# A change to a kernel

A Trainium2 kernel in raw Bass for eight cores. Each change is traced through the code before it is run; then its result is given, and at the end why.

## The inputs

From the reference program:

~~~python
kernel_name = 'mk_metaformer_d1_conv_nhwc384_1a5eb8'
_drawn_inputs = setup_inputs
def setup_inputs(seed: int = 0):
    np.random.seed(seed)
    _w = jnp.asarray
    def _rec_inputs():
        import jax
        import jax.numpy as jnp
        _gk = jax.random.key(seed)
        x = -0.0005963 + 1.001 * jax.random.normal(jax.random.fold_in(_gk, 1), (8, 32, 32, 384), jnp.float32)
        return x
    x = _rec_inputs()
    def _L0_conv_setup():
        import jax, jax.numpy as jnp
        import numpy as np
        B, H, W, DIM = (8, 32, 32, 384)
        HEAD_DIM = 32
        NUM_HEADS = DIM // HEAD_DIM
        ATTN_DIM = NUM_HEADS * HEAD_DIM
        GP_NUM = 20
        key = jax.random.key(seed)
        k1, k2, k3, k4 = jax.random.split(key, 4)
        x = jax.random.normal(k1, (B, H, W, DIM), dtype=jnp.float32)
        W_qkv = jax.random.normal(k2, (DIM, 3 * ATTN_DIM), dtype=jnp.float32) * DIM ** (-0.5)
        gp_w = jax.random.normal(k3, (GP_NUM, DIM), dtype=jnp.float32) * DIM ** (-0.5)
        t_param = jnp.ones((1,), dtype=jnp.float32)
        W_proj = jax.random.normal(k4, (ATTN_DIM, DIM), dtype=jnp.float32) * ATTN_DIM ** (-0.5)
        return {'x': x, 'W_qkv': W_qkv, 'gp_w': gp_w, 't_param': t_param, 'W_proj': W_proj}
    _L0_conv_all = _L0_conv_setup()
    _L0_conv_in = {k: v for k, v in _L0_conv_all.items() if k in ('W_qkv', 'gp_w', 't_param', 'W_proj', )}
    del _L0_conv_all
    def _L0_ffn_setup():
        import jax, jax.numpy as jnp
        import numpy as np
        D_MODEL = 384
        D_FF = 1536
        key = jax.random.key(seed)
        k_x, k1, k2, k3, k4 = jax.random.split(key, 5)
        std = 0.02
        return {'x': jax.random.normal(k_x, (16, 2048, D_MODEL), dtype=jnp.float32), 'c_fc_1': std * jax.random.normal(k1, (1536, 32), dtype=jnp.float32), 'c_fc_2': std * jax.random.normal(k2, (1, 12), dtype=jnp.float32), 'c_proj_1': std * jax.random.normal(k3, (32, 1536), dtype=jnp.float32), 'c_proj_2': std * jax.random.normal(k4, (12, 1), dtype=jnp.float32)}
    _L0_ffn_all = _L0_ffn_setup()
    _L0_ffn_in = {k: v for k, v in _L0_ffn_all.items() if k in ('c_fc_1', 'c_fc_2', 'c_proj_1', 'c_proj_2', )}
    del _L0_ffn_all
    return {
        "x": x,
        "L0_conv_W_qkv": _L0_conv_in["W_qkv"],
        "L0_conv_gp_w": _L0_conv_in["gp_w"],
        "L0_conv_t_param": _L0_conv_in["t_param"],
        "L0_conv_W_proj": _L0_conv_in["W_proj"],
        "L0_ffn_c_fc_1": _L0_ffn_in["c_fc_1"],
        "L0_ffn_c_fc_2": _L0_ffn_in["c_fc_2"],
        "L0_ffn_c_proj_1": _L0_ffn_in["c_proj_1"],
        "L0_ffn_c_proj_2": _L0_ffn_in["c_proj_2"],
    }
def setup_inputs(seed=0):
    import zlib
    import numpy as np
    out = dict(_drawn_inputs(seed))
    spreads = {}
    factors = {'L0_conv_gp_w': 8.0,
     'L0_ffn_c_fc_1': 8.0,
     'L0_ffn_c_fc_2': 8.0,
     'L0_ffn_c_proj_1': 8.0,
     'L0_ffn_c_proj_2': 8.0}
    for name, (base, spread) in spreads.items():
        noise = np.random.default_rng([zlib.crc32(name.encode()), seed]).standard_normal(out[name].shape)
        drawn = base * np.exp(spread * noise) if base else spread * noise
        out[name] = jnp.asarray(drawn.astype(out[name].dtype))
    for name, factor in factors.items():
        out[name] = (out[name] * factor).astype(out[name].dtype)
    return out
~~~

## The kernel

This version passes the check below. Parts that the changes do not touch are left out, as marked.

~~~python
from contextlib import ExitStack
import concourse.bass as bass
from concourse import mybir
F32 = mybir.dt.float32
F32R = mybir.dt.float32r
ALU = mybir.AluOpType
ACT = mybir.ActivationFunctionType
X = mybir.AxisListType.X
P = 128
CORES = 8
TOK, DIM = 1024, 384
HEAD_DIM, GP_NUM, FF = 32, 20, 1536
HEADS = DIM // HEAD_DIM
HG = P // HEAD_DIM
GROUPS = HEADS // HG
KC = DIM // P
TT = TOK // P
CH = 512
NC = TOK // CH
KRON = 32
KIN = DIM // KRON
FB = FF // P
NT = HG * TT
SCALE = float(HEAD_DIM) ** -0.5
SPLIT = 3 * HEAD_DIM
AUG = SPLIT + 2
TILES = HEADS * TT
LAG = 13
AV_LAG = 3
RING, COPIES, VALUES, G_SLOTS = 6, 3, 4, 2
AV_PARTS = P // HEAD_DIM
AV_W = TOK // AV_PARTS
PIECES = 4
PIECE = TOK // PIECES
S_BANK, ST_BANK, GG_BANK, AV_BANK, SIDE_BANK = 0, 2, 4, 6, 7
CHUNK = 2
# ... lines 37 to 44 stand in the diff
LOGIT_BANKS = (SIDE_BANK, AV_BANK)
DIRECT = 3
def over(first, steps, pieces=6):
# ... lines 48 to 54 stand in the diff
    ("q", 2, 1, over(42, 4)), ("k", 2, 0, over(46, 3)), ("lse", 5, 0, (49,)),
    ("k", 2, 1, over(50, 4)), ("logit", 2, 0, (54,)), ("logit", 2, 1, (56,)), ("lse", 6, 0, (57,)),
    ("v", 2, 0, over(58, 6)), ("g", 2, 0, (64,)), ("lse", 7, 0, (65,)), ("g", 2, 1, (66,)),
    ("v", 2, 1, over(67, 6)), ("lse", 8, 0, (73,)),
# ... lines 59 to 70 stand in the diff
def s_at(step):
    return [s for s in range(TILES) if (max(s - 2, 0) if s <= FILL else s - 1) == step]
def st_bank(j):
    return ST_BANK if j <= DRAIN else (ST_BANK, GG_BANK, S_BANK)[(j - 1 - DRAIN) % 3]
def gg_bank(j):
    return GG_BANK if j <= DRAIN else (GG_BANK, S_BANK, ST_BANK)[(j - DRAIN) % 3]
def side_turn(what, g, part):
# ... lines 78 to 83 stand in the diff
    return sum(side_bank(n) == side_bank(turn) for n in range(turn))
def side_done(what, g, part):
    return SIDE[side_turn(what, g, part)][3][-1] + 1
def split_step(what, g, piece):
    return max(side_done(what, g, piece // 2) + 1 + piece % 2, SPLIT_FROM.get((what, g), 0) + piece)
# ... lines 89 to 95 stand in the diff
        def sb(name, shape, dt=F32):
            return ctx.enter_context(nc.sbuf_tensor(name, shape, dt))
# ... lines 98 to 115 stand in the diff
        x_var, x_rstd = sb("x_var", [P, TT]), sb("x_rstd", [P, TT])
# ... lines 117 to 123 stand in the diff
        g_hi, g_lo = sb("g_hi", [P, TOK], F32R), sb("g_lo", [P, TOK], F32R)
        q_st = sb("q_st", [AUG, HG, TOK], F32R)
# ... lines 126 to 131 left out
        neg_s = sb("neg_s", [P, COPIES, TOK])
# ... lines 133 to 138 left out
        o_s = sb("o_s", [P, 2, AV_W])
        attn_flat = attn[:, :, :].rearrange("p r n -> p (r n)")
# ... lines 141 to 157 stand in the diff
            sem("x_stat"), sem("x_var_ok"), sem("x_rstd_ok"), sem("xn_ok"), sem("xt_mm"), sem("xt_ok"))
        qk0_mm, qk0_hi, qk0_lo, q0_whole = sem("qk0_mm"), sem("qk0_hi"), sem("qk0_lo"), sem("q0_whole")
        logit0_mm, logit0_ok, g0_hi = sem("logit0_mm"), sem("logit0_ok"), sem("g0_hi")
        side_mm, side_free, alt_free = sem("side_mm"), sem("side_free"), sem("alt_free")
        split_hi, q_split, k_split, g_split = sem("split_hi"), sem("q_split"), sem("k_split"), sem("g_split")
        stacked = [sem(f"stacked{h}") for h in range(HG)]
        g_stacked = [sem(f"g_stacked{h}") for h in range(G_SLOTS)]
        g_exp, g_rec, g_ok = sem("g_exp"), sem("g_rec"), sem("g_ok")
        s_mm, s_max, s_exp, s_log, lse_ok, lse_hi_ok = (
            sem("s_mm"), sem("s_max"), sem("s_exp"), sem("s_log"), sem("lse_ok"), sem("lse_hi_ok"))
        lse_in = [sem(f"lse_in{h}") for h in range(HG)]
        st_mm, st_exp, gg_mm, a_ok = sem("st_mm"), sem("st_exp"), sem("gg_mm"), sem("a_ok")
# ... lines 170 to 181 stand in the diff
            engine.wait_ge(side_mm, side_turn(what, g, part) + 1)
        def wait_taken(engine, what, g, part):
            turn = side_turn(what, g, part)
            engine.wait_ge(freed(turn), turns_before(turn) + 1)
# ... lines 186 to 188 left out
            return [item[:3] for item in SIDE if item[3][-1] + 1 == s]
        block = ctx.enter_context(nc.Block())
# ... lines 191 to 203 stand in the diff
                    sp.dma_start(dst[HEAD_DIM * r:HEAD_DIM * (r + 1), slot, :].bitcast(F32),
                                 parts[r][rows, :].bitcast(F32)).then_inc(signal, 16)
            def rows_of(hd):
                return slice(HEAD_DIM * (hd % HG), HEAD_DIM * (hd % HG + 1))
# ... lines 208 to 227 left out
            def load_lse(hd):
                for r, part in enumerate((lse_hi, lse_lo)):
                    if r == 0:
                        sp.wait_ge(lse_hi_ok, hd + 1)
                    else:
                        wait_taken(sp, "lse", hd, 0)
                    sp.dma_start(q_st[SPLIT + r:SPLIT + r + 1, hd % HG, :].bitcast(F32).rearrange("o (t n) -> o t n", n=P),
# ... lines 235 to 243 stand in the diff
            stack_q(0, (2,))
            sp.wait_ge(qk0_hi, 2 * NC)
            stack_k(0, (0, 2))
            sp.wait_ge(qk0_lo, 2 * NC)
# ... lines 248 to 251 left out
            jobs = []
            for hd in range(HEADS):
                g = hd // HG
                if g > 0:
                    passed = TT * (hd - HG) + TT + LAG
                    jobs.append((max(split_step("q", g, PIECES - 1) + 1, passed), restack_q, hd))
                    jobs.append((max(split_step("k", g, PIECES - 1) + 1, passed + 0.1), restack_k, hd))
# ... lines 259 to 277 stand in the diff
            pool.memset(minus_half[:, :], -0.5).then_inc(pool_step, 1)
            pool.memset(eps1[:, :], 1e-6).then_inc(pool_step, 1)
            pool.memset(ident[:, :], 0.0).then_inc(pool_step, 1)
# ... lines 281 to 286 left out
            for t in range(TT):
                pool.wait_ge(x_stat, t + 1)
                pool.tensor_tensor(x_var[:, t:t + 1], x_stats_s[:, t, 7:8], eps1[:, :], ALU.add).then_inc(x_var_ok, 1)
                pool.wait_ge(x_var_ok, t + 1)
                pool.tensor_tensor(x_rstd[:, t:t + 1], x_var[:, t:t + 1], minus_half[:, :],
                                   ALU.pow).then_inc(x_rstd_ok, 1)
# ... lines 293 to 299 stand in the diff
                rows_r = slice(KRON * r, KRON * (r + 1))
                pool.tensor_tensor(fc1_s[rows_r, :], attn_flat[rows_r, TT * DIM:TT * DIM + FF],
                                   fc1_s[rows_r, :].bitcast(F32), ALU.subtract).then_inc(fc1_ok, 1)
# ... lines 303 to 305 left out
            def split(whole, hi, lo, piece, done):
                cols = slice(piece * PIECE, (piece + 1) * PIECE)
# ... lines 308 to 313 left out
            def split_piece(what, g, piece):
                if piece % 2 == 0:
                    wait_taken(pool, what, g, piece // 2)
                if piece == 0 and g > 0:
                    if what == "g":
                        for slot in range(G_SLOTS):
                            pool.wait_ge(g_stacked[slot], 6 * 16 * (HG // G_SLOTS) * g)
# ... lines 321 to 323 left out
                if what == "q":
                    split(q_src, q_hi, q_lo, piece, q_split)
                elif what == "k":
# ... lines 327 to 332 stand in the diff
                    cols = slice(TT * hd, TT * (hd + 1))
                    pool.wait_ge(s_log, hd + 1)
                    pool.tensor_tensor(neg_lse[:, cols], neg_max[:, cols], log_sum[:, cols],
                                       ALU.subtract).then_inc(lse_ok, 1)
                j = s - LAG
                if 0 <= j < TILES:
# ... lines 339 to 348 left out
                    first = m * P + h * HEAD_DIM
                    pool.tensor_tensor(vc[:, j % VALUES, :], v_s[:, g % 2, first:first + HEAD_DIM],
                                       crec[:, j:j + 1].broadcast_to([P, HEAD_DIM]), ALU.mult).then_inc(vc_ok, 1)
                if s in GW_NORM:
                    g = GW_NORM.index(s)
                    pool.wait_ge(g_rec, g + 1)
                    pool.tensor_tensor(gw[:, :, 0:GP_NUM], gw[:, :, 0:GP_NUM],
                                       grec[:, :].unsqueeze(2).broadcast_to([P, NT, GP_NUM]), ALU.mult).then_inc(g_ok, 1)
                    if g == 0:
# ... lines 358 to 385 stand in the diff
            act.dma_start(wqkv[:, :, DIM:DIM + P], w_qkv[:, :, DIM:DIM + P]).then_inc(qk0_in, 16)
            act.dma_start(gpb[:, :, :], gp_blocks).then_inc(gp_in, 16)
# ... lines 388 to 415 left out
            def side(what, g, part):
# ... lines 417 to 420 left out
                turn = side_turn(what, g, part)
                side_ps, done = ps[:, side_bank(turn), :], freed(turn)
# ... lines 423 to 430 left out
                elif what == "v":
                    if part == 0 and g >= 2:
                        act.wait_ge(vc_ok, NT * (g - 1))
                    act.copy(v_s[:, g % 2, half], side_ps).then_inc(done, 1)
                elif what == "g" and g == 0:
                    act.copy(g_hi[:, half], side_ps).then_inc(g0_hi, 1)
                elif what == "g":
# ... lines 438 to 451 stand in the diff
                act.activation(log_sum[:, cols], row_sum[:, cols], ACT.Ln).then_inc(s_log, 1)
            def exp_products(j):
# ... lines 454 to 460 left out
            for s in range(STEPS):
# ... lines 462 to 484 left out
                if s in GW_EXP:
                    g = GW_EXP.index(s)
                    if g == 0:
                        act.wait_ge(logit0_ok, NC)
                        act.wait_ge(t_dve, 4)
                    else:
                        for part in range(NC):
# ... lines 492 to 504 stand in the diff
                    act.wait_ge(p_mm, (q - HIDDEN) // 2 + 1)
# ... lines 506 to 521 stand in the diff
                    take_mlp(TAKE_MLP.index(q))
            take_mlp(CHUNKS - 1)
        @block.tensor
        def _(pe):
            pe.wait_ge(ident_ok, 1)
            def transpose_x(t):
                pe.wait_ge(xn_ok, t + 1)
                for k in range(KC):
                    mm = pe.transpose(ps[:, t, k * P:(k + 1) * P], xn[:, t, k * P:(k + 1) * P], ident[:, :])
                mm.then_inc(xt_mm, 1)
            def qk0(n, first, tiles):
# ... lines 533 to 535 left out
                tok, col, at = slice(first * P, (first + tiles) * P), (n % 2) * DIM, first * P % CH
                for k in range(KC):
                    mm = pe.matmul(ps[:, n, at:at + tiles * P], wqkv[:, k, col:col + P], xn_t[:, k, tok],
# ... lines 539 to 576 left out
            def side(turn, what, g, part, piece, pieces):
# ... lines 578 to 593 left out
                elif what == "v":
                    if turn == side_turn("v", 0, 0) and piece == 0:
                        pe.wait_ge(qkv_in, 16 * 2)
                    for n in range(4 * KC * piece // pieces, 4 * KC * (piece + 1) // pieces):
                        i, k = divmod(n, KC)
                        t = 4 * part + i
                        mm = pe.matmul(side_ps[:, i * P:(i + 1) * P], xn_t[:, k, t * P:(t + 1) * P],
                                       wqkv[:, k, 2 * DIM + g * P:2 * DIM + (g + 1) * P],
                                       start=(k == 0), stop=(k == KC - 1))
                elif what == "logit":
                    if part == 0:
                        wait_taken(pe, "q", g, 1)
                    mm = logits(g, part, SIDE_BANK)
                elif what == "g":
                    if part == 0:
                        pe.wait_ge(g_ok, g + 1)
                    for i in range(4):
                        t = 4 * part + i
                        mm = pe.transpose(side_ps[:, i * P:(i + 1) * P],
# ... lines 613 to 625 stand in the diff
                if piece == pieces - 1:
                    mm.then_inc(side_mm, 1)
            def scores(s):
                hd, t = divmod(s, TT)
                g, h = divmod(hd, HG)
                if s < DIRECT:
                    for c in range(NC):
                        if s == 1 or s == 2 and c == 1:
                            mm = direct_scores(s, c)
# ... lines 635 to 680 left out
            def weigh_values(j):
# ... lines 682 to 687 left out
                for c in range(AV_PARTS):
                    mm = pe.matmul(ps[HEAD_DIM * c:HEAD_DIM * (c + 1), AV_BANK, 0:AV_W], vc[:, j % VALUES, :],
                                   attn[:, j % RING, c * AV_W:(c + 1) * AV_W], start=(m == 0), stop=(m == TT - 1))
                mm.then_inc(av_mm, 1)
            for s in range(STEPS):
# ... lines 693 to 701 left out
                for turn, (what, g, part, at) in enumerate(SIDE):
                    for piece, its_step in enumerate(at):
                        if its_step == s:
                            side(turn, what, g, part, piece, len(at))
# ... lines 706 to 735 stand in the diff
                    f = 2 * n + i
                    mm = pe.matmul(ps[:, H_BANKS[q % len(H_BANKS)], i * CW:(i + 1) * CW], fc1_s[:, f * P:(f + 1) * P],
                                   z_s[:, c, :], start=True, stop=True)
                mm.then_inc(h_mm, 1)
            def mlp_out(r):
                c, n = divmod(r, KC)
                pe.wait_ge(h_ok, 2 * r + 2)
                if n == 0 and c > 0:
                    pe.wait_ge(p_ev, c)
                for i in range(4):
                    pair, half = 2 * r + i // 2, i % 2
                    mm = pe.matmul(ps[KRON * i:KRON * (i + 1), P_BANK, 0:CW], p1_s[:, 4 * n + i, :],
                                   hidden_s[:, pair % HIDDEN, half * CW:(half + 1) * CW], start=(n == 0), stop=(n == KC - 1))
# ... lines 749 to 790 stand in the diff
            def mark(ins):
                steps[0] += 1
                ins.then_inc(dve_step, 1)
            def settle():
                dve.wait_ge(dve_step, steps[0])
            def step(ins):
                mark(ins)
# ... lines 798 to 809 stand in the diff
                dve.bn_aggr(x_stats_s[:, t, 6:8], x_stats_s[:, t, 0:6]).then_inc(x_stat, 1)
            norm_x(TT - 2)
            norm_x(TT - 1)
            dve.wait_ge(t_in, 16)
            dve.tensor_scalar(tpar[:, 7:8], tpar[:, 0:1], -1.0, None, ALU.mult).then_inc(t_neg, 1)
# ... lines 815 to 863 left out
            for s in range(STEPS):
# ... lines 865 to 875 left out
                if 0 <= j < TILES:
                    a = attn[:, j % RING, :]
                    dve.wait_ge(st_exp, j + 1)
# ... lines 879 to 939 stand in the diff
    import concourse.bacc as bacc
    from concourse.bass_utils import run_bass_kernel_spmd
    def rows(w):
        w = np.asarray(w)
        return np.ascontiguousarray(w.reshape(-1, P, w.shape[1]).transpose(1, 0, 2))
    gp = np.asarray(L0_conv_gp_w).reshape(GROUPS, HG, GP_NUM, HEAD_DIM)
# ... lines 946 to 951 stand in the diff
        "w_proj_last": np.ascontiguousarray(np.tile(np.asarray(L0_conv_W_proj)[DIM - HEAD_DIM:], (AV_PARTS, 1))),
        "gp_blocks": blocks.reshape(P, GROUPS, HG * GP_NUM),
# ... lines 954 to 961 stand in the diff
    nc = bacc.Bacc("TRN2", target_bir_lowering=False, num_devices=CORES)
    args = [nc.dram_tensor(name, a.shape, mybir.dt.from_np(a.dtype), kind="ExternalInput").ap()
            for name, a in in_maps[0].items()]
    args.append(nc.dram_tensor("out", (TOK, DIM), F32, kind="ExternalOutput").ap())
# ... lines 966 to 968 left out
~~~

## The check

Each version is built for the chip and then run in the instruction-level simulator with its race detector on. The run must end, and the outputs must be finite and agree with the reference within bounds. A version can fail by a data race, a semaphore race, a deadlock, NaN or inf, wrong values, a read of memory that it has not written, or a refusal by the build. The simulator fills memory that was never written with NaN and refuses most reads of bytes that still belong to an earlier tile.

## Change 1, to the kernel above

~~~diff
--- before.py
+++ after.py
@@ -37,8 +37,10 @@
 CHUNKS = TT // CHUNK
 CW = CHUNK * P
 TILE_BANKS = (0, 1, 2)
-Z_BANK, H_BANKS, P_BANK, E_BANKS = 4, (5, 6, 7), 3, (2, 0)
-PAIRS, HIDDEN = FB // 2, 8
+Z_BANK, H_BANKS, P_BANK = 4, (5, 6, 7), 3
+PAIRS, HIDDEN = FB // 2, 12
+WIDE = DIM + KRON
+BY_HAND = 2
 DRAIN = TILES - LAG
 FILL = LAG - 1
 assert FILL % 3 == 0
@@ -48,7 +50,7 @@
     return tuple(first + i * steps // pieces for i in range(pieces))
 SIDE = [
     ("v", 0, 0, over(0, 3)), ("g", 0, 0, (3,)), ("g", 0, 1, (4,)), ("v", 0, 1, over(5, 3)),
-    ("lse", 0, 0, (8,)), ("q", 1, 0, over(8, 4)), ("q", 1, 1, over(12, 4)), ("logit", 1, 0, (16,)), ("lse", 1, 0, (17,)),
+    ("lse", 0, 0, (8,)), ("q", 1, 0, over(8, 4)), ("m", 0, 0, (11,)), ("q", 1, 1, over(12, 4)), ("logit", 1, 0, (16,)), ("lse", 1, 0, (17,)),
     ("logit", 1, 1, (18,)), ("k", 1, 0, over(19, 3)), ("k", 1, 1, over(22, 3)), ("lse", 2, 0, (25,)),
     ("v", 1, 0, over(26, 4)), ("g", 1, 0, (30,)), ("g", 1, 1, (32,)), ("lse", 3, 0, (33,)),
     ("v", 1, 1, over(34, 4)), ("q", 2, 0, over(38, 3)), ("lse", 4, 0, (41,)),
@@ -59,12 +61,16 @@
     ("proj", 0, 0, (74, 75)), ("proj", 0, 1, (76, 77)), ("proj", 0, 2, (78, 79)), ("lse", 9, 0, (81,)),
     ("proj", 0, 3, (82, 83)), ("proj", 1, 4, over(84, 2, 4)), ("proj", 1, 5, over(86, 3, 4)), ("lse", 10, 0, (89,)),
     ("proj", 1, 6, over(90, 3, 4)), ("proj", 1, 7, over(93, 3, 4)), ("lse", 11, 0, (97,)),
+    ("proj", 2, 0, (99, 100)), ("proj", 2, 1, (101, 102)), ("proj", 2, 2, (103, 104)), ("proj", 2, 3, (105, 106)),
 ]
+CENTRE_AT = 7
+X_BLOCKS_AT = tuple(range(57, 57 + 2 * TT, 2))
 GW_EXP, GW_SUM, GW_NORM = (0, 20, 58), (1, 21, 59), (2, 22, 60)
 FILL_TURNS = 6
 SPLIT_FROM = {("q", 2): 48, ("k", 2): 52}
-CENTRE, TAKE_Z, TAKE_MLP = (1, 3, 6, 9), (3, 9, 14), (8, 14, 20)
-PROJECT_AT, TURN_AT, BACK_AT = (2, 5), (1, 3, 6, 9, 12, 14), (10, 16, 22)
+TAKE_Z, TAKE_MLP = (4, 10, 16), (9, 15, 21)
+PROJECT_AT, TURN_AT, BACK_AT = (0, 1, 4), (3, 5, 8, 11, 14, 17), (12, 18)
+OUT_AT = {8: (0, 1, 2), 14: (3, 4, 5), 20: (6, 7, 8), 22: (9,), 23: (10,)}
 STEPS = TILES + LAG + AV_LAG + 2
 def s_bank(s):
     return (S_BANK, ST_BANK, GG_BANK)[s % 3] if s < FILL else S_BANK
@@ -78,6 +84,8 @@
     return [item[:3] for item in SIDE].index((what, g, part))
 def shares():
     return [(g, t) for what, g, t, _ in SIDE if what == "proj"]
+def share_of(g):
+    return ((0,), (0, 1), (1,))[g]
 def side_bank(turn):
     return AV_BANK if turn < FILL_TURNS and turn % 2 else SIDE_BANK
 def turns_before(turn):
@@ -89,7 +97,7 @@
 def splits_at(step):
     return [(what, g, piece) for what in "qkg" for g in range(1, GROUPS) for piece in range(PIECES)
             if split_step(what, g, piece) == step]
-def metaformer_layer(nc, x, w_qkv, w_proj, w_proj_last, gp_blocks, t_param, fc1, fc2, p1, p2, out):
+def metaformer_layer(nc, x, w_qkv, w_proj, w_proj_last, gp_blocks, t_param, fc1, fc2, fc2_blocks, w_proj_t, p1, p2_blocks, out):
     x_t = x.rearrange("(t p) c -> t p c", p=P)
     out_t = out.rearrange("(t p) c -> t p c", p=P)
     with ExitStack() as ctx:
@@ -98,18 +106,19 @@
         def sem(name):
             return ctx.enter_context(nc.semaphore(name))
         wqkv = sb("wqkv", [P, KC, 3 * DIM])
-        wproj = sb("wproj", [P, KC, DIM])
+        wproj = sb("wproj", [P, KC, WIDE])
         gpb = sb("gpb", [P, GROUPS, HG * GP_NUM])
         fc1_s = sb("fc1_s", [P, FF], F32R)
-        w_last = sb("w_last", [P, DIM])
+        w_last = sb("w_last", [P, WIDE])
         f2_s = sb("f2_s", [P, KIN])
         p1_s = sb("p1_s", [P, FB, KRON])
-        p2_s = sb("p2_s", [P, KIN])
+        p2_s = sb("p2_s", [P, DIM])
+        f2_blocks, f2_sum, f2_mean = sb("f2_blocks", [P, KC, KRON]), sb("f2_sum", [P, 1]), sb("f2_mean", [P, 1])
         ident = sb("ident", [P, P])
         tpar = sb("tpar", [P, 8])
         minus_half, minus_one = sb("minus_half", [P, 1]), sb("minus_one", [P, 1])
         eps1, eps2 = sb("eps1", [P, 1]), sb("eps2", [P, 1])
-        y = sb("y", [P, TT, DIM])
+        y = sb("y", [P, TT, WIDE])
         xn_t = sb("xn_t", [P, KC, TOK])
         attn_t = sb("attn_t", [P, GROUPS, TOK])
         x_stats_s = sb("x_stats_s", [P, TT, 8])
@@ -117,7 +126,7 @@
         y_stats_s = sb("y_stats_s", [P, TT, 8])
         y_var, y_rstd = sb("y_var", [P, TT]), sb("y_rstd", [P, TT])
         z_s = sb("z_s", [P, CHUNKS, CW], F32R)
-        sum4 = sb("sum4", [P, KRON])
+        mean_part = sb("mean_part", [P, TT])
         q_src, kg_src = sb("q_src", [P, TOK]), sb("kg_src", [P, TOK])
         q_hi, q_lo = sb("q_hi", [P, TOK], F32R), sb("q_lo", [P, TOK], F32R)
         k_hi, k_lo = sb("k_hi", [P, TOK], F32R), sb("k_lo", [P, TOK], F32R)
@@ -141,17 +150,21 @@
         xn = attn_flat[:, 0:TT * DIM].rearrange("p (t c) -> p t c", c=DIM)
         fc1_raw = attn_flat[:, TT * DIM:TT * DIM + FF]
         hidden_s = attn_flat[:, 0:HIDDEN * CH].rearrange("p (f n) -> p f n", n=CH)
-        copies_flat = neg_s[:, :, :].rearrange("p r n -> p (r n)")
-        yw = copies_flat[:, 0:TT * DIM].rearrange("p (t c) -> p t c", c=DIM)
-        z_sum = attn_flat[:, HIDDEN * CH:HIDDEN * CH + TT * KRON].rearrange("p (t j) -> p t j", j=KRON)
-        z4 = kg_src[:, :].rearrange("p (t r j) -> p t r j", r=P // KRON, j=KRON)
-        part_s = q_src[:, 0:2 * DIM].rearrange("p (i c) -> p i c", c=DIM)
+        w_proj_t_raw = attn_flat[:, TT * DIM + FF:TT * DIM + FF + KC * DIM].rearrange("p (k d) -> p k d", d=DIM)
+        z4 = g_hi[:, :].rearrange("p (t r j) -> p t r j", r=P // KRON, j=KRON)
+        x_blocks = q_src[:, 0:DIM].rearrange("p (j i) -> p j i", i=KIN)
+        x_halves = q_src[:, DIM:DIM + 6 * KRON].rearrange("p (j i) -> p j i", i=6)
+        x_thirds = q_src[:, DIM + 6 * KRON:DIM + 9 * KRON].rearrange("p (j i) -> p j i", i=3)
+        x_pair = q_src[:, DIM + 9 * KRON:DIM + 10 * KRON]
+        part_s = q_src[:, 0:2 * WIDE].rearrange("p (i c) -> p i c", c=WIDE)
         mlp_part = o_s
         ps = ctx.enter_context(nc.psum_tensor("ps", [P, 8, CH], F32))
         def wide(bank):
             return ps[:, bank:bank + NC, :].rearrange("p a n -> p (a n)")
         x_loaded = [sem(f"x_loaded{i}") for i in range(TT // 2)]
         qk0_in, qkv_in, gp_in, weights_in, t_in = sem("qk0_in"), sem("qkv_in"), sem("gp_in"), sem("weights_in"), sem("t_in")
+        fc1_in, last_in, centred_ok, x_part_ok, x_part_step = (
+            sem("fc1_in"), sem("last_in"), sem("centred_ok"), sem("x_part_ok"), sem("x_part_step"))
         ident_ok, const_ok = sem("ident_ok"), sem("const_ok")
         t_neg, t_exp, t_act, t_dve, fc1_ok = sem("t_neg"), sem("t_exp"), sem("t_act"), sem("t_dve"), sem("fc1_ok")
         x_stat, x_var_ok, x_rstd_ok, xn_ok, xt_mm, xt_ok = (
@@ -170,12 +183,11 @@
         c_ok, vc_ok, av_mm, av_ev = sem("c_ok"), sem("vc_ok"), sem("av_mm"), sem("av_ev")
         attn_in = [sem("attn_in0"), sem("attn_in1")]
         part_ok = sem("part_ok")
-        pj_mm, y_ok, y_stat, y_var_ok, y_rstd_ok, yw_ok = (
-            sem("pj_mm"), sem("y_ok"), sem("y_stat"), sem("y_var_ok"), sem("y_rstd_ok"), sem("yw_ok"))
-        y_centred = sem("y_centred")
-        z_sum_ok, z4_ok, z_mm, zh_ok, zl_ok = sem("z_sum_ok"), sem("z4_ok"), sem("z_mm"), sem("zh_ok"), sem("zl_ok")
-        h_mm, h_ok, p_mm, p_ev, e_mm, e_ok = sem("h_mm"), sem("h_ok"), sem("p_mm"), sem("p_ev"), sem("e_mm"), sem("e_ok")
-        out_ok, last_ok, sum4_ok = sem("out_ok"), sem("last_ok"), sem("sum4_ok")
+        pj_mm, y_ok, y_stat, y_var_ok, y_rstd_ok = (
+            sem("pj_mm"), sem("y_ok"), sem("y_stat"), sem("y_var_ok"), sem("y_rstd_ok"))
+        z_hi_ok, z4_ok, z_mm, z_ok = sem("z_hi_ok"), sem("z4_ok"), sem("z_mm"), sem("z_ok")
+        h_mm, h_ok, p_mm, p_ev, e_mm = sem("h_mm"), sem("h_ok"), sem("p_mm"), sem("p_ev"), sem("e_mm")
+        out_ok = sem("out_ok")
         stored = sem("stored")
         dve_step, pool_step = sem("dve_step"), sem("pool_step")
         def wait_turn(engine, what, g, part):
@@ -191,13 +203,15 @@
         @block.sync
         def _(sp):
             for i in range(TT // 2):
-                sp.dma_start(y[:, 2 * i:2 * i + 2, :],
+                sp.dma_start(y[:, 2 * i:2 * i + 2, 0:DIM],
                              x_t[2 * i:2 * i + 2].rearrange("t p c -> p t c")).then_inc(x_loaded[i], 16)
             sp.dma_start(tpar[:, 0:1], t_param).then_inc(t_in, 16)
-            sp.dma_start(fc1_raw, fc1).then_inc(weights_in, 16)
+            sp.dma_start(fc1_raw, fc1).then_inc(fc1_in, 16)
             sp.dma_start(wqkv[:, :, P:DIM], w_qkv[:, :, P:DIM]).then_inc(qkv_in, 16)
             sp.dma_start(wqkv[:, :, DIM + P:3 * DIM], w_qkv[:, :, DIM + P:3 * DIM]).then_inc(qkv_in, 16)
-            for dst, src in ((wproj[:, :, :], w_proj), (w_last[:, :], w_proj_last), (f2_s[:, :], fc2), (p1_s[:, :, :], p1), (p2_s[:, :], p2)):
+            for dst, src in ((f2_s[:, :], fc2), (f2_blocks[:, :, :], fc2_blocks), (w_proj_t_raw, w_proj_t),
+                             (wproj[:, :, 0:DIM], w_proj), (w_last[:, 0:DIM], w_proj_last), (p1_s[:, :, :], p1),
+                             (p2_s[:, :], p2_blocks)):
                 sp.dma_start(dst, src).then_inc(weights_in, 16)
             def stack(parts, dst, rows, slot, signal, places=range(3)):
                 for r in places:
@@ -235,9 +249,14 @@
                                  part[:, :].bitcast(F32)).then_inc(lse_in[hd % HG], 16)
             def load_attn(hd):
                 sp.wait_ge(av_ev, hd + 1)
-                for c in range(AV_PARTS):
+                for c in range(BY_HAND * P // AV_W if hd == HEADS - 1 else 0, AV_PARTS):
                     sp.dma_start(attn_t[rows_of(hd), hd // HG, c * AV_W:(c + 1) * AV_W],
                                  o_s[HEAD_DIM * c:HEAD_DIM * (c + 1), hd % 2, :]).then_inc(attn_in[hd % 2], 16)
+            def load_last(_):
+                wait_taken(sp, "m", 0, 0)
+                for c in range(AV_PARTS):
+                    sp.dma_start(w_last[HEAD_DIM * c:HEAD_DIM * (c + 1), DIM:WIDE],
+                                 wproj[P - HEAD_DIM:P, KC - 1, DIM:WIDE]).then_inc(last_in, 16)
             sp.wait_ge(qk0_hi, 2 * NC - 1)
             stack_q(0, (0, 1))
             sp.wait_ge(qk0_lo, 2 * NC - 1)
@@ -259,19 +278,18 @@
                 jobs.append((max(split_step("g", g, PIECES - 1) + 1.5 if g > 0 else side_done("g", g, 1) + 1.5,
                                   TT * (hd - G_SLOTS) + TT + LAG + 0.5), stack_g, hd))
                 jobs.append((SIDE[side_turn("lse", hd, 0)][3][0] + 1.2, load_lse, hd))
-                if hd < HEADS - 1:
-                    jobs.append((TT * hd + TT + LAG + AV_LAG + 0.7, load_attn, hd))
+                jobs.append((TT * hd + TT + LAG + AV_LAG + 0.7, load_attn, hd))
+            jobs.append((side_done("m", 0, 0) + 1.3, load_last, 0))
             for _, job, hd in sorted(jobs, key=lambda j: j[0]):
                 job(hd)
             def store(a, b):
-                sp.dma_start(out_t[a:b].rearrange("t p c -> p t c"), y[:, a:b, :]).then_inc(stored, 16)
+                sp.dma_start(out_t[a:b].rearrange("t p c -> p t c"), y[:, a:b, 0:DIM]).then_inc(stored, 16)
             for c in range(CHUNKS - 1):
-                sp.wait_ge(out_ok, c + 1)
+                sp.wait_ge(out_ok, CHUNK * (c + 1))
                 store(CHUNK * c, CHUNK * (c + 1))
-            sp.wait_ge(last_ok, 1)
-            store(TT - 1, TT)
-            sp.wait_ge(out_ok, CHUNKS)
-            store(TT - CHUNK, TT - 1)
+            for t in range(TT - CHUNK, TT):
+                sp.wait_ge(out_ok, t + 1)
+                store(t, t + 1)
             sp.wait_ge(stored, 16 * (CHUNKS - 1 + CHUNK))
         @block.gpsimd
         def _(pool):
@@ -293,7 +311,7 @@
             pool.wait_ge(x_rstd_ok, TT)
             pool.memset(k_st[SPLIT:AUG, :, :].bitcast(F32), 1.0).then_inc(const_ok, 1)
             pool.wait_ge(const_ok, 2)
-            pool.wait_ge(weights_in, 16 * 6)
+            pool.wait_ge(fc1_in, 16)
             pool.tensor_copy(fc1_s[:, :], fc1_raw).then_inc(fc1_ok, 1)
             pool.wait_ge(fc1_ok, 1)
             def rest_of_fc1(r):
@@ -327,6 +345,24 @@
                     split(kg_src, k_hi, k_lo, piece, k_split)
                 else:
                     split(kg_src, g_hi, g_lo, piece, g_split)
+            x_steps = [0]
+            def x_step(ins):
+                x_steps[0] += 1
+                ins.then_inc(x_part_step, 1)
+                pool.wait_ge(x_part_step, x_steps[0])
+            def x_part(t):
+                if t == 0:
+                    wait_taken(pool, "logit", GROUPS - 1, NC - 1)
+                    pool.wait_ge(centred_ok, 2)
+                z = y[:, t, DIM:WIDE]
+                x_step(pool.tensor_tensor(x_blocks, y[:, t, 0:DIM].rearrange("p (j i) -> p j i", i=KIN),
+                                          f2_s[:, :].unsqueeze(1).broadcast_to([P, KRON, KIN]), ALU.mult))
+                x_step(pool.tensor_tensor(x_halves, x_blocks[:, :, 0:6], x_blocks[:, :, 6:12], ALU.add))
+                x_step(pool.tensor_tensor(x_thirds, x_halves[:, :, 0:3], x_halves[:, :, 3:6], ALU.add))
+                x_step(pool.tensor_tensor(x_pair, x_thirds[:, :, 0], x_thirds[:, :, 1], ALU.add))
+                x_step(pool.tensor_tensor(z, x_pair, x_thirds[:, :, 2], ALU.add))
+                x_step(pool.tensor_tensor(mean_part[:, t:t + 1], x_stats_s[:, t, 6:7], f2_sum[:, :], ALU.mult))
+                pool.tensor_tensor(z, z, mean_part[:, t:t + 1].broadcast_to([P, KRON]), ALU.subtract).then_inc(x_part_ok, 1)
             for s in range(STEPS):
                 if s % TT == 0 and 0 < s <= TILES:
                     hd = s // TT - 1
@@ -358,28 +394,23 @@
                         pool.wait_ge(g_ok, 1)
                         rest_of_fc1(3)
                         pool.wait_ge(fc1_ok, 3)
+                if s in X_BLOCKS_AT:
+                    x_part(X_BLOCKS_AT.index(s))
                 for what, g, t in turns_at(s):
                     if what == "proj":
                         wait_taken(pool, what, g, t)
+                        pool.wait_ge(x_part_ok, t + 1)
+                        if g == GROUPS - 1:
+                            pool.wait_ge(part_ok, shares().index((0, t)) + 1)
                         pool.tensor_tensor(y[:, t, :], y[:, t, :], part_s[:, shares().index((g, t)) % 2, :],
                                            ALU.add).then_inc(part_ok, 1)
                 for what, g, piece in splits_at(s):
                     split_piece(what, g, piece)
             for t in range(TT):
-                pool.wait_ge(y_centred, t + 1)
-                blocks = yw[:, t, :].rearrange("p (j i) -> p j i", i=KIN)
-                pool.tensor_tensor(blocks, blocks, f2_s[:, :].unsqueeze(1).broadcast_to([P, KRON, KIN]),
-                                   ALU.mult).then_inc(yw_ok, 1)
                 pool.wait_ge(y_stat, t + 1)
                 pool.tensor_tensor(y_var[:, t:t + 1], y_stats_s[:, t, 7:8], eps2[:, :], ALU.add).then_inc(y_var_ok, 1)
                 pool.wait_ge(y_var_ok, t + 1)
                 pool.tensor_tensor(y_rstd[:, t:t + 1], y_var[:, t:t + 1], minus_half[:, :], ALU.pow).then_inc(y_rstd_ok, 1)
-            for c in range(CHUNKS - 1):
-                these = slice(CHUNK * c, CHUNK * (c + 1))
-                pool.wait_ge(e_ok, c + 1)
-                pool.tensor_tensor(y[:, these, :], y[:, these, :], yw[:, these, :], ALU.add).then_inc(out_ok, 1)
-            pool.wait_ge(e_ok, CHUNKS)
-            pool.tensor_tensor(y[:, TT - CHUNK, :], y[:, TT - CHUNK, :], yw[:, TT - CHUNK, :], ALU.add).then_inc(out_ok, 1)
         @block.scalar
         def _(act):
             act.dma_start(wqkv[:, :, 0:P], w_qkv[:, :, 0:P]).then_inc(qk0_in, 16)
@@ -438,14 +469,18 @@
                     if part == 0:
                         act.wait_ge(k_split, g)
                     act.copy(kg_src[:, half], side_ps).then_inc(done, 1)
+                elif what == "m":
+                    act.copy(wproj[:, :, DIM:WIDE],
+                             side_ps[:, 0:KC * KRON].rearrange("p (k j) -> p k j", j=KRON)).then_inc(done, 1)
                 elif what == "proj":
                     n = shares().index((g, part))
                     if n == 0:
                         act.wait_ge(q_split, GROUPS - 1)
                         wait_taken(act, "logit", GROUPS - 1, 1)
+                        act.wait_ge(x_part_ok, TT)
                     if n >= 2:
                         act.wait_ge(part_ok, n - 1)
-                    act.copy(part_s[:, n % 2, :], side_ps[:, 0:DIM]).then_inc(done, 1)
+                    act.copy(part_s[:, n % 2, :], side_ps[:, 0:WIDE]).then_inc(done, 1)
             def log_sums(hd):
                 cols = slice(TT * hd, TT * (hd + 1))
                 act.wait_ge(s_exp, TT * (hd + 1))
@@ -492,13 +527,9 @@
                             wait_taken(act, "logit", g, part)
                     act.activation(gw[:, :, 0:GP_NUM], gw[:, :, 0:GP_NUM], ACT.Exp, scale=tpar[:, 6:7]).then_inc(g_exp, 1)
             act.preload_act_table(ACT.Gelu)
-            def centre_y(t):
-                act.wait_ge(y_stat, t + 1)
-                act.activation(yw[:, t, :], y[:, t, :], ACT.Identity, bias=y_stats_s[:, t, 6:7],
-                               scale=-1.0).then_inc(y_centred, 1)
             def take_z(c):
                 act.wait_ge(z_mm, CHUNK * (c + 1))
-                act.copy(z_s[:, c, :], ps[:, Z_BANK, 0:CW]).then_inc(zh_ok, 1)
+                act.copy(z_s[:, c, :], ps[:, Z_BANK, 0:CW]).then_inc(z_ok, 1)
             def gelu(q):
                 act.wait_ge(h_mm, q + 1)
                 if q >= HIDDEN:
@@ -506,16 +537,14 @@
                 act.activation(hidden_s[:, q % HIDDEN, :], ps[:, H_BANKS[q % len(H_BANKS)], :], ACT.Gelu).then_inc(h_ok, 1)
             def take_mlp(c):
                 act.wait_ge(p_mm, (c + 1) * KC)
+                if c == 1:
+                    act.wait_ge(attn_in[(HEADS - 1) % 2], 16 * (AV_PARTS * HEADS // 2 - BY_HAND * P // AV_W))
                 if c >= 2:
-                    act.wait_ge(e_mm, c - 1)
+                    act.wait_ge(e_mm, CHUNK * (c - 1))
                 act.copy(mlp_part[:, c % 2, :], ps[:, P_BANK, 0:CW]).then_inc(p_ev, 1)
-            for t in range(4):
-                centre_y(t)
             take_z(0)
             for q in range(CHUNKS * PAIRS):
                 gelu(q)
-                if q in CENTRE:
-                    centre_y(4 + CENTRE.index(q))
                 if q in TAKE_Z:
                     take_z(1 + TAKE_Z.index(q))
                 if q in TAKE_MLP:
@@ -613,13 +642,21 @@
                                           gw[:, HG * t:HG * (t + 1), :].rearrange("p h m -> p (h m)"), ident[:, :])
                 elif what == "proj":
                     if piece == 0:
-                        pe.wait_ge(weights_in, 16 * 6)
+                        pe.wait_ge(weights_in, 16 * 7)
                         for n in range(2):
-                            pe.wait_ge(attn_in[n], 16 * AV_PARTS * HG // 2 * (g + 1))
-                    i, k = divmod(piece, g + 1)
-                    cols = slice(DIM // 2 * i, DIM // 2 * (i + 1))
+                            pe.wait_ge(attn_in[n], 16 * AV_PARTS * HG // 2 * (share_of(g)[-1] + 1))
+                        wait_taken(pe, "m", 0, 0)
+                    i, n = divmod(piece, len(share_of(g)))
+                    k, cols = share_of(g)[n], slice(WIDE // 2 * i, WIDE // 2 * (i + 1))
                     mm = pe.matmul(side_ps[:, cols], attn_t[:, k, part * P:(part + 1) * P], wproj[:, k, cols],
-                                   start=(k == 0), stop=(k == g))
+                                   start=(n == 0), stop=(k == share_of(g)[-1]))
+                elif what == "m":
+                    pe.wait_ge(weights_in, 16 * 7)
+                    pe.wait_ge(centred_ok, 3)
+                    for d in range(KC):
+                        for k in range(KC):
+                            mm = pe.matmul(side_ps[:, d * KRON:(d + 1) * KRON], w_proj_t_raw[:, k, d * P:(d + 1) * P],
+                                           f2_blocks[:, k, :], start=(k == 0), stop=(k == KC - 1))
                 else:
                     pe.wait_ge(lse_ok, g + 1)
                     mm = pe.transpose(side_ps[0:TT, 0:P], neg_lse[:, TT * g:TT * (g + 1)], ident[:, :])
@@ -706,30 +743,33 @@
             def project(t):
                 if t >= len(TILE_BANKS):
                     pe.wait_ge(y_ok, t - len(TILE_BANKS) + 1)
-                here = ps[:, TILE_BANKS[t % len(TILE_BANKS)], 0:DIM]
+                here = ps[:, TILE_BANKS[t % len(TILE_BANKS)], 0:WIDE]
                 tok, rows = slice(t * P, (t + 1) * P), slice(0, P - HEAD_DIM)
-                alone = (1, t) in shares()
-                if not alone:
-                    pe.matmul(here, attn_t[:, 1, tok], wproj[:, 1, :], start=True, stop=False)
-                pe.matmul(here, attn_t[rows, KC - 1, tok], wproj[rows, KC - 1, :], start=alone, stop=False)
-            def project_last(t):
+                if t >= BY_HAND:
+                    if t == BY_HAND or t * P % AV_W == 0:
+                        parts = t * P // AV_W - BY_HAND * P // AV_W + 1
+                        pe.wait_ge(attn_in[(HEADS - 1) % 2], 16 * (AV_PARTS * (HEADS // 2 - 1) + parts))
+                    pe.matmul(here, attn_t[:, KC - 1, tok], wproj[:, KC - 1, :], start=True, stop=True).then_inc(pj_mm, 1)
+                    return
+                pe.matmul(here, attn_t[rows, KC - 1, tok], wproj[rows, KC - 1, :], start=True, stop=False)
                 if t == 0:
                     pe.wait_ge(av_ev, HEADS)
+                    pe.wait_ge(last_in, 16 * AV_PARTS)
                 c, i = divmod(t * P, AV_W)
                 rows = slice(HEAD_DIM * c, HEAD_DIM * (c + 1))
-                pe.matmul(ps[:, TILE_BANKS[t % len(TILE_BANKS)], 0:DIM], o_s[rows, (HEADS - 1) % 2, i:i + P], w_last[rows, :],
+                pe.matmul(here, o_s[rows, (HEADS - 1) % 2, i:i + P], w_last[rows, :],
                           start=False, stop=True).then_inc(pj_mm, 1)
             def turn(t):
                 pe.wait_ge(z4_ok, t + 1)
                 c, i = divmod(t, CHUNK)
                 if i == 0 and c > 0:
-                    pe.wait_ge(zl_ok, c)
-                pe.transpose(ps[:, Z_BANK, i * P:(i + 1) * P], z4[:, t, :, :].rearrange("p r j -> p (r j)"),
+                    pe.wait_ge(z_ok, c)
+                pe.transpose(ps[:, Z_BANK, i * P:(i + 1) * P], z4[:, t, :, :].rearrange("p r j -> p (r j)").bitcast(F32),
                              ident[:, :]).then_inc(z_mm, 1)
             def hidden_pair(q):
                 c, n = divmod(q, PAIRS)
                 if n == 0:
-                    pe.wait_ge(zl_ok, c + 1)
+                    pe.wait_ge(z_ok, c + 1)
                 if q >= len(H_BANKS):
                     pe.wait_ge(h_ok, q - len(H_BANKS) + 1)
                 for i in range(2):
@@ -749,42 +789,36 @@
                 mm.then_inc(p_mm, 1)
             def back_to_tokens(c):
                 pe.wait_ge(p_ev, c + 1)
-                if c == 0:
-                    pe.wait_ge(sum4_ok, 1)
-                if c < 2:
-                    pe.wait_ge(y_ok, 6 + c)
-                else:
-                    pe.wait_ge(e_ok, c - 1)
                 for i in range(CHUNK):
-                    mm = pe.matmul(ps[:, E_BANKS[c % 2], i * KRON:(i + 1) * KRON], mlp_part[:, c % 2, i * P:(i + 1) * P],
-                                   sum4[:, :], start=True, stop=True)
-                mm.then_inc(e_mm, 1)
+                    t = CHUNK * c + i
+                    if t < len(TILE_BANKS):
+                        pe.wait_ge(y_ok, TT)
+                    else:
+                        pe.wait_ge(out_ok, t - len(TILE_BANKS) + 1)
+                    pe.matmul(ps[:, TILE_BANKS[t % len(TILE_BANKS)], 0:DIM], mlp_part[:, c % 2, i * P:(i + 1) * P],
+                              p2_s[:, :], start=True, stop=True).then_inc(e_mm, 1)
             for n in range(2):
                 pe.wait_ge(attn_in[n], 16 * AV_PARTS * (HEADS // 2 - n))
-            for t in range(4):
+            for t in range(3):
                 project(t)
-                project_last(t)
             turn(0)
+            project(3)
+            turn(1)
             project(4)
-            project_last(4)
-            turn(1)
-            project(5)
-            project_last(5)
             pe.wait_ge(fc1_ok, 3)
             for q in range(CHUNKS * PAIRS):
                 hidden_pair(q)
-                if q % 2 == 0 and q >= 4:
-                    mlp_out(q // 2 - 2)
+                for r in OUT_AT.get(q, ()):
+                    mlp_out(r)
                 if q in PROJECT_AT:
-                    project(6 + PROJECT_AT.index(q))
-                    project_last(6 + PROJECT_AT.index(q))
+                    project(5 + PROJECT_AT.index(q))
                 if q in TURN_AT:
                     turn(2 + TURN_AT.index(q))
                 if q in BACK_AT:
                     back_to_tokens(BACK_AT.index(q))
-            for r in range(CHUNKS * KC - 2, CHUNKS * KC):
-                mlp_out(r)
-            back_to_tokens(CHUNKS - 1)
+            mlp_out(CHUNKS * KC - 1)
+            for c in range(len(BACK_AT), CHUNKS):
+                back_to_tokens(c)
         @block.vector
         def _(dve):
             steps = [0]
@@ -798,12 +832,12 @@
                 settle()
             def norm_x(t):
                 dve.wait_ge(x_rstd_ok, t + 1)
-                dve.tensor_scalar(xn[:, t, :], y[:, t, :], x_stats_s[:, t, 6:7], x_rstd[:, t:t + 1],
+                dve.tensor_scalar(xn[:, t, :], y[:, t, 0:DIM], x_stats_s[:, t, 6:7], x_rstd[:, t:t + 1],
                                   ALU.subtract, ALU.mult).then_inc(xn_ok, 1)
             for t in range(TT):
                 if t % 2 == 0:
                     dve.wait_ge(x_loaded[t // 2], 16)
-                mark(dve.bn_stats(x_stats_s[:, t, 0:6], y[:, t, :]))
+                mark(dve.bn_stats(x_stats_s[:, t, 0:6], y[:, t, 0:DIM]))
                 if t >= 2:
                     norm_x(t - 2)
                 settle()
@@ -879,61 +913,47 @@
                     dve.wait_ge(gg_mm, j + 1)
                     dve.tensor_tensor_reduce(a, wide(gg_bank(j)), a, 1.0, 1e-8, ALU.mult, ALU.add,
                                              csum[:, j:j + 1]).then_inc(a_ok, 1)
+                if s == CENTRE_AT:
+                    dve.wait_ge(weights_in, 16 * 7)
+                    dve.tensor_reduce(f2_sum[:, :], f2_s[:, :], X, ALU.add).then_inc(centred_ok, 1)
+                    dve.wait_ge(centred_ok, 1)
+                    dve.tensor_scalar(f2_mean[:, :], f2_sum[:, :], 1.0 / DIM, None, ALU.mult).then_inc(centred_ok, 1)
+                    dve.wait_ge(centred_ok, 2)
+                    dve.tensor_scalar(f2_blocks[:, :, :], f2_blocks[:, :, :], f2_mean[:, :], None,
+                                      ALU.subtract).then_inc(centred_ok, 1)
                 if s in GW_SUM:
                     g = GW_SUM.index(s)
                     dve.wait_ge(g_exp, g + 1)
                     step(dve.tensor_reduce(gsum[:, :], gw[:, :, 0:GP_NUM], X, ALU.add))
                     dve.reciprocal(grec[:, :], gsum[:, :]).then_inc(g_rec, 1)
-            def add_blocks(t):
-                dve.wait_ge(yw_ok, t + 1)
-                dve.tensor_reduce(z_sum[:, t, :], yw[:, t, :].rearrange("p (j i) -> p j i", i=KIN), X,
-                                  ALU.add).then_inc(z_sum_ok, 1)
-            def scale_z(t):
+            def z_hi(t):
                 dve.wait_ge(y_rstd_ok, t + 1)
-                dve.wait_ge(z_sum_ok, t + 1)
-                dve.tensor_scalar(z4[:, t, :, :], z_sum[:, t, :].unsqueeze(1).broadcast_to([P, P // KRON, KRON]),
-                                  y_rstd[:, t:t + 1], -1.0, ALU.mult, ALU.mult).then_inc(z4_ok, 1)
-            def rest_of_z(c):
-                dve.wait_ge(zh_ok, c + 1)
-                dve.tensor_tensor(z_s[P // 2:P, c, :], ps[P // 2:P, Z_BANK, 0:CW], z_s[P // 2:P, c, :].bitcast(F32),
-                                  ALU.subtract).then_inc(zl_ok, 1)
-            def spread(c, first, tiles, done):
-                w = tiles * KRON
-                these = slice(CHUNK * c + first, CHUNK * c + first + tiles)
-                dve.tensor_tensor(yw[:, these, :].rearrange("p t (j i) -> p (t j) i", i=KIN),
-                                  ps[:, E_BANKS[c % 2], first * KRON:first * KRON + w].unsqueeze(2).broadcast_to([P, w, KIN]),
-                                  p2_s[:, :].unsqueeze(1).broadcast_to([P, w, KIN]), ALU.mult).then_inc(done, 1)
-            dve.wait_ge(s_exp, TILES)
+                dve.tensor_scalar(z4[:, t, 0:2, :], y[:, t, DIM:WIDE].unsqueeze(1).broadcast_to([P, 2, KRON]),
+                                  y_rstd[:, t:t + 1], None, ALU.mult).then_inc(z_hi_ok, 1)
+            def z_lo(t):
+                dve.wait_ge(z_hi_ok, t + 1)
+                dve.scalar_tensor_tensor(z4[:, t, 2:4, :], y[:, t, DIM:WIDE].unsqueeze(1).broadcast_to([P, 2, KRON]),
+                                         y_rstd[:, t:t + 1], z4[:, t, 0:2, :].bitcast(F32),
+                                         ALU.mult, ALU.subtract).then_inc(z4_ok, 1)
             dve.wait_ge(part_ok, len(shares()))
-            dve.tensor_reduce(sum4[:, :], ident[:, :].rearrange("p (i j) -> p j i", j=KRON), X, ALU.add).then_inc(sum4_ok, 1)
             for t in range(TT):
                 dve.wait_ge(pj_mm, t + 1)
-                dve.tensor_tensor(y[:, t, :], ps[:, TILE_BANKS[t % len(TILE_BANKS)], 0:DIM], y[:, t, :],
+                dve.tensor_tensor(y[:, t, :], ps[:, TILE_BANKS[t % len(TILE_BANKS)], 0:WIDE], y[:, t, :],
                                   ALU.add).then_inc(y_ok, 1)
-                if t >= 2:
-                    scale_z(t - 2)
-                if t % 2 == 0 and t >= 4:
-                    rest_of_z((t - 4) // 2)
+                if t >= 1:
+                    z_hi(t - 1)
                 dve.wait_ge(y_ok, t + 1)
-                mark(dve.bn_stats(y_stats_s[:, t, 0:6], y[:, t, :]))
+                mark(dve.bn_stats(y_stats_s[:, t, 0:6], y[:, t, 0:DIM]))
+                if t >= 1:
+                    z_lo(t - 1)
                 settle()
                 dve.bn_aggr(y_stats_s[:, t, 6:8], y_stats_s[:, t, 0:6]).then_inc(y_stat, 1)
-                if t >= 1:
-                    add_blocks(t - 1)
-            scale_z(TT - 2)
-            rest_of_z(2)
-            add_blocks(TT - 1)
-            scale_z(TT - 1)
-            for c in range(CHUNKS - 1):
-                dve.wait_ge(e_mm, c + 1)
-                spread(c, 0, CHUNK, e_ok)
-                if c == 0:
-                    rest_of_z(3)
-            dve.wait_ge(e_mm, CHUNKS)
-            for i in range(CHUNK):
-                spread(CHUNKS - 1, i, 1, e_ok)
-            dve.wait_ge(e_ok, CHUNKS - 1 + CHUNK)
-            dve.tensor_tensor(y[:, TT - 1, :], y[:, TT - 1, :], yw[:, TT - 1, :], ALU.add).then_inc(last_ok, 1)
+            z_hi(TT - 1)
+            z_lo(TT - 1)
+            for t in range(TT):
+                dve.wait_ge(e_mm, t + 1)
+                dve.tensor_tensor(y[:, t, 0:DIM], ps[:, TILE_BANKS[t % len(TILE_BANKS)], 0:DIM], y[:, t, 0:DIM],
+                                  ALU.add).then_inc(out_ok, 1)
 def kernel(x, L0_conv_W_qkv, L0_conv_gp_w, L0_conv_t_param, L0_conv_W_proj,
            L0_ffn_c_fc_1, L0_ffn_c_fc_2, L0_ffn_c_proj_1, L0_ffn_c_proj_2):
     import numpy as np
@@ -946,6 +966,11 @@
     blocks = np.zeros((HG, HEAD_DIM, GROUPS, HG, GP_NUM), gp.dtype)
     for j in range(HG):
         blocks[j, :, :, j, :] = gp[:, j].transpose(2, 0, 1)
+    c = np.arange(DIM)
+    fc2_blocks = np.zeros((DIM, KRON), np.asarray(L0_ffn_c_fc_2).dtype)
+    fc2_blocks[c, c // KIN] = np.asarray(L0_ffn_c_fc_2).reshape(KIN)[c % KIN]
+    p2_blocks = np.zeros((P // KRON, KRON, DIM), np.asarray(L0_ffn_c_proj_2).dtype)
+    p2_blocks[:, c // KIN, c] = np.asarray(L0_ffn_c_proj_2).reshape(KIN)[c % KIN]
     arrays = {
         "w_qkv": rows(L0_conv_W_qkv),
         "w_proj": rows(L0_conv_W_proj),
@@ -954,8 +979,10 @@
         "t_param": np.ascontiguousarray(np.broadcast_to(np.asarray(L0_conv_t_param).reshape(1, 1), (P, 1))),
         "fc1": np.ascontiguousarray(np.tile(np.asarray(L0_ffn_c_fc_1).T, (4, 1))),
         "fc2": np.ascontiguousarray(np.broadcast_to(np.asarray(L0_ffn_c_fc_2).reshape(1, KIN), (P, KIN))),
+        "fc2_blocks": rows(fc2_blocks),
+        "w_proj_t": rows(np.asarray(L0_conv_W_proj).T),
         "p1": np.ascontiguousarray(np.asarray(L0_ffn_c_proj_1).reshape(KRON, FB, P).transpose(2, 1, 0)),
-        "p2": np.ascontiguousarray(np.broadcast_to(np.asarray(L0_ffn_c_proj_2).reshape(1, KIN), (P, KIN))),
+        "p2_blocks": p2_blocks.reshape(P, DIM),
     }
     tokens = np.asarray(x).reshape(CORES, TOK, DIM)
     in_maps = [{"x": np.ascontiguousarray(tokens[c]), **arrays} for c in range(CORES)]
~~~

### Trace

1. Hunks in order.
- Constants: HIDDEN 8→12, E_BANKS dropped, WIDE=416, BY_HAND=2.
- SIDE: gains ("m",0,0) at step 11 and ("proj",2,0..3) at 99-106. New CENTRE_AT, X_BLOCKS_AT, OUT_AT, and new TURN, BACK and PROJECT lists.
- Buffers: wproj, w_last and y widened to WIDE; p2_s is [P, DIM]; new f2_blocks, f2_sum, f2_mean, mean_part; sum4, yw and z_sum dropped.
- Aliases: w_proj_t_raw in attn, z4 in g_hi, x_blocks and its partial sums in q_src.
- Semaphores: fc1_in, last_in, centred_ok, x_part_ok, x_part_step, z_hi_ok, z_ok.
- SP: load_attn(11) sends only parts 1..3; load_last; stores per out_ok.
- Pool: x_part; proj sums all of y[:, t, :]; final loops shortened.
- ACT: "m" copy, part_s of width 416, take_z and take_mlp waits.
- PE: "m" matmuls, proj by share_of, project with partial attn_in waits, back_to_tokens in TILE_BANKS.
- DVE: centring at step 7, z_hi/z_lo, final add.
- Host: fc2_blocks, w_proj_t, p2_blocks.

2. Do the attn aliases fit? attn holds 6·1024=6144 floats per partition. xn ends at 3072, fc1_raw at 4608, w_proj_t_raw at 4608+1152=5760. hidden_s takes 12·512=6144 exactly. w_proj_t_raw lies in slots 4 and 5, first overwritten for j=4 (step 17 and nearby), after PE's "m" at step 11. The ST matmul of j=4 follows "m" on PE, and the Trainium skill (TensorE) says MATMULs complete in program order, so the exp that waits for st_mm is behind the read. This closes.

3. Does "m" shift banks wrongly? The turns are v, g, g, v, lse0, q1.0, m: index 6. FILL_TURNS is 6, so turns 0..5 keep their banks and m gets bank 7, after lse0 is taken. q1.1 at step 12 waits for m's copy, and no printed line makes ACT's copy wait on q1.1. The sum is out[p,j] = Σ w_proj_t[c, d·128+p]·f2_blocks[c,j], that is W_proj times the centred blocks, stored in wproj[:, :, 384:416]. Each d group finishes before the next start clears the bank's bits. Correct.

4. Is the centring right? f2_mean = f2_sum/384, subtracted from every block entry, gives mean removal for the attention part. For the x part, Pool sums x·f2 over 12 and subtracts mean_x·f2_sum. Each dependent DVE step waits for centred_ok 1, 2; PE waits for 3, Pool for 2. f2_s reaches Pool through DVE's wait of 16·7, which counts all seven DMAs. Sound.

5. x_part in q_src: 384+192+96+32=704 floats of 1024. x_part(0) at step 57 waits for logit (2,1) to be taken, hence for PE's q_src reads. Every dependent Pool step waits through x_step. Pool's q splits of group 2 begin at step 48, before it; their inner lines are left out. ACT's first part_s write, which overlaps, waits for x_part_ok 8; the x_parts run at 57..71 and proj starts at 74. Each y[:, t, 384:416] is written by x_part before proj adds to it. This closes on the printed lines.

6. Shares: tiles 0-3 get k=0 from (0,t) and k=1 from (2,t); tiles 4-7 get both from (1,t); k=2 comes in project. That gives 12 shares. DVE waits part_ok 12, and Pool's last turn is at step 107 of 114. For g=2 PE waits 16·4·2·2=256 on each attn_in, four whole heads.

7. The MLP schedule, for deadlock. project 0,1,2, turn 0, project 3, turn 1, project 4; then 5,6,7 at q=0,1,4. turn(0) needs z4_ok 1, set in DVE trip t=1, which needs pj_mm 2: available. take_z(1) follows gelu(4) and needs turn(3) at q=5, whose hidden_pair(5) needs h_ok 3. mlp_out 0..2 at q=8 need h_ok up to 6; take_mlp(0) after gelu(9) needs p_mm 3. back(0) at q=12 needs p_ev 1 and y_ok 8. gelu(18) needs p_mm 4, given at q=14. mlp_out(9) at q=22 needs p_ev 3, after gelu(21). Last: mlp_out(11), back(2), back(3) need h_ok 24, p_ev 3 and 4, and out_ok up to 5. No cycle.

8. hidden_s reuse: gelu(12) waits p_mm 1, so pairs 0 and 1 have been read; gelu(23) waits 6, pair 11 read. TILE_BANKS reuse: tile 3 in bank 0 waits for out_ok 1, tiles 0-2 for y_ok 8. Bank 7 in hidden_pair(2) is behind turn(0), hence z4_ok, hence part_ok 12, hence ACT's last side copy. z4 carries hi, hi, lo, lo, and DVE's z_lo waits z_hi_ok. mlp_part times p2_blocks sums the four quadrants. Values agree.

9. Now the last head. SP issues, once av_ev reaches 12, three DMAs without a wait between them:
`for c in range(BY_HAND * P // AV_W if hd == HEADS - 1 else 0, AV_PARTS)` gives c=1,2,3, each `.then_inc(attn_in[hd % 2], 16)`, all on attn_in[1]. Earlier heads 1,3,5,7,9 leave it at 5·4·16=320; the finish is 368.
PE waits: t=2 has parts = 1-1+1 = 1, so attn_in[1] ≥ 16·(20+1)=336, then reads attn_t[:, 2, 256:384], written by the c=1 DMA. t=4 waits 352, for the c=2 columns; t=6 waits 368.

10. Can 336 be met without c=1 having landed? Each DMA's 16 comes as +1 from several engines. The Trainium skill's DMA page says completion is not FIFO per issuing engine and that two DMAs in flight on one semaphore can let an early completion of the later one fill the count. Sixteen increments drawn from c=1, c=2 and c=3 meet 336 while some engine of c=1 is still writing. Nothing else orders PE with it: the opening loop waits only 16·4·(6-1)=320 on attn_in[1], and av_ev concerns o_s, not attn_t. The same holds for 352 against c=2. Only 368, all three, is safe.

11. Are the whole-count waits of other new code different? weights_in waits 112 of 112, last_in 64 of 64, fc1_in has one DMA, stored waits 80 of 80. take_mlp(1) waits 16·(24-1)=368 before overwriting o_s[:, 1], the full count. These close; project's waits at t=2 and t=4 stand on a partial count.

12. Forecast. The arithmetic, schedule and aliases close. The one fault found is the partial wait on attn_in[1] (336, then 352) while three DMAs share that semaphore, in every schedule that issues them back to back. A detector should name it as a wait that different increments can meet; the related outcome is a data race on attn_t between DMA and PE. Should same-queue DMAs be taken as ordered, the version would pass.

Verdict before the run: it fails with a semaphore race (chance of passing: 30 in 100).

### Result

The version failed with a semaphore race.

~~~text
SemaphoreRace: PE (I-3818) waits for semaphore $169 attn_in1 >= 336, which can be met by SP (I-370) (incremented it to 336) and also by SP (I-372) (incremented it to 368): on hardware the wait may pass after either.
~~~

## Trying a fix

Step 10 found this fault. The message's PE wait for attn_in1 >= 336 is `project(2)`; its two SP increments, to 336 and to 368, belong to the c=1 and c=3 DMAs of head 11. The t=4 wait for 352 has the same slip, so each part needs its own semaphore.

~~~diff
--- before.py
+++ after.py
@@ -183,4 +183,5 @@
         c_ok, vc_ok, av_mm, av_ev = sem("c_ok"), sem("vc_ok"), sem("av_mm"), sem("av_ev")
         attn_in = [sem("attn_in0"), sem("attn_in1")]
+        tail_in = [sem(f"tail_in{c}") for c in range(AV_PARTS)]
         part_ok = sem("part_ok")
         pj_mm, y_ok, y_stat, y_var_ok, y_rstd_ok = (
@@ -251,6 +252,7 @@
                 sp.wait_ge(av_ev, hd + 1)
                 for c in range(BY_HAND * P // AV_W if hd == HEADS - 1 else 0, AV_PARTS):
+                    signal = tail_in[c] if hd == HEADS - 1 else attn_in[hd % 2]
                     sp.dma_start(attn_t[rows_of(hd), hd // HG, c * AV_W:(c + 1) * AV_W],
-                                 o_s[HEAD_DIM * c:HEAD_DIM * (c + 1), hd % 2, :]).then_inc(attn_in[hd % 2], 16)
+                                 o_s[HEAD_DIM * c:HEAD_DIM * (c + 1), hd % 2, :]).then_inc(signal, 16)
             def load_last(_):
                 wait_taken(sp, "m", 0, 0)
@@ -539,5 +541,6 @@
                 act.wait_ge(p_mm, (c + 1) * KC)
                 if c == 1:
-                    act.wait_ge(attn_in[(HEADS - 1) % 2], 16 * (AV_PARTS * HEADS // 2 - BY_HAND * P // AV_W))
+                    for part_in in tail_in[BY_HAND * P // AV_W:]:
+                        act.wait_ge(part_in, 16)
                 if c >= 2:
                     act.wait_ge(e_mm, CHUNK * (c - 1))
@@ -748,6 +751,5 @@
                 if t >= BY_HAND:
                     if t == BY_HAND or t * P % AV_W == 0:
-                        parts = t * P // AV_W - BY_HAND * P // AV_W + 1
-                        pe.wait_ge(attn_in[(HEADS - 1) % 2], 16 * (AV_PARTS * (HEADS // 2 - 1) + parts))
+                        pe.wait_ge(tail_in[t * P // AV_W], 16)
                     pe.matmul(here, attn_t[:, KC - 1, tok], wproj[:, KC - 1, :], start=True, stop=True).then_inc(pj_mm, 1)
                     return
~~~

Each of `tail_in[1]`, `tail_in[2]` and `tail_in[3]` gets one DMA's 16, so tiles 2, 4 and 6 wait for exactly the columns they read, and `take_mlp(1)` waits for all three reads of `o_s[:, 1]`. `attn_in[1]` now ends at 320, which its printed waits never exceed. Four more semaphores should fit. The main risk is a second fault hidden by the first, in the large rewrite around left-out lines. Chance of passing: 77 in 100.

The patched version passed the check.

The run confirms that one semaphore for each part clears the message and that no second fault shows; the patched version was not run on a chip. It cures the fault and keeps the overlap: tiles 2, 4 and 6 still wait only for the part they read, and `take_mlp(1)` for all three. `tail_in[0]` is declared and stays unused. No run tested the mended wait at `t` = 4 alone.

## Why change 1 failed

The deciding rule is on the Trainium skill's DMA page: a DMA's 16 arrives as separate increments, completion is not FIFO per issuing engine, and a later DMA on a shared semaphore can fill an earlier one's count.

A chip could be harmed: `project(2)` could multiply stale rows 96 to 127. That page records such stale reads on trn2; this kernel on a chip is not run.

The first kernel had `if hd < HEADS - 1` before `load_attn`, so no such partial wait existed.

The trace in hindsight. Steps 9 and 10 decided it, and they hold. The result settles step 12's alternative that same-queue DMAs count as ordered: the detector does not take the increments of head 11's three DMAs so. Step 11's full counts (112, 64, 80, 368) recount; the patched version replaces the 368 wait with one per part. Steps 3 and 5 lean on left-out side and split lines, which the patched version's pass supports in the simulator only.

To carry over. When a change lets several DMAs in flight raise one semaphore and a consumer starts on part of them, check each wait for at least a count. The total of everything issued is safe. A smaller count is safe where each increment beyond it is ordered after the wait, or after the increments that the wait counts. Where neither holds, as with the three DMAs of head 11, give each DMA its own semaphore, or have the issuing engine wait before it issues the later one.
